# A change to a kernel

A Trainium2 kernel in raw Bass for eight cores. Each change is traced through the code before it is run; then its result is given, and at the end why.

## The inputs

From the reference program:

~~~python
kernel_name = 'mk_decoder_preln_d1_seqx_r4_973a48'
~~~

The reference program's inputs, by name, type and shape, before any split over the cores:

~~~text
x: float32 [8, 512, 256]
ctx_1024: float32 [8, 512, 256]
L0_attn_W_in: float32 [768, 256]
L0_attn_W_out: float32 [256, 256]
L0_attn_f_w1: float32 [2, 64, 1]
L0_attn_f_b1: float32 [2, 64]
L0_attn_f_w2: float32 [2, 256, 64]
L0_attn_f_b2: float32 [2, 256]
L0_xattn_ifgate_w: float32 [16, 768]
L0_xattn_ifgate_b: float32 [16]
L0_xattn_outnorm_w: float32 [256]
L0_ffn_W1: float32 [1024, 256]
L0_ffn_b1: float32 [1024]
L0_ffn_W2: float32 [256, 1024]
L0_ffn_b2: float32 [256]
~~~

## The kernel

This version passes the check below. Parts that the changes do not touch are left out, as marked.

~~~python
from contextlib import ExitStack
import numpy as np
from concourse import mybir
F32 = mybir.dt.float32
F32R = mybir.dt.float32r
BF16 = mybir.dt.bfloat16
ALU = mybir.AluOpType
ACT = mybir.ActivationFunctionType
AX_X = mybir.AxisListType.X
P = 128
CORES = 8
L, D = 512, 256
NT = L // P
KT = D // P
HALF = L // 2
ORDER, HID = 2, 64
NFFT = 2 * L
FJ = 4
WORKED = (1, 0, 2, 3)
MATS = 12
NS = 2 * FJ
FC = NS * P
LN_EPS = 1e-5
NH, DH = 8, 32
HT = P // DH
CAP = 15.0
DEN_EPS, RMS_EPS = 5e-5, 1e-6
V1 = DH + 1
HV = NH * V1
GV = HT * V1
PAIRS = (NT - 1) * NT // 2
NEN = PAIRS + (NT - 1) + NT
NEG = -1e30
FF = 1024
FT = FF // P
Q_EPS = 1e-5
ROUND = 1.5 * 2.0**23
X3_BANKS = ((3, 7), (6, 2))
TWINS = NH // 2
DECAYS = 2 * TWINS
DECAY_BANKS = tuple((3, 7, 6)[n % 3] for n in range(DECAYS))
POOL_DECAYS = (7,)
EXPONENT_MASKED = (2, 6, 7)
BOUND = 1e30
UNFOLDED = (1, 2, 0, 3)
PROJECTED_BANKS = (0, 1, 2, 6)
SCORE_BANKS = (0, 1, 4, 5)
VECTOR_SCORES = (0, 1, 6, 7)
SCALAR_SCORES = (2, 3, 4, 5)
POOL_MASKED = (2, 3)
FF_STEPS = 2 * FT
FF_BANKS = (0, 1, 3, 7)
RESULTS = (slice(0, 2), slice(2, 3), slice(3, 4))
FF_AHEAD = 4
def second_folds(j, cs):
    return ((cs + j) % 2,) if j < FJ // 2 else (0, 1)
def matrix(j, cs):
    return 2 * j + cs if j < FJ // 2 else FJ + 4 * (j - FJ // 2) + 2 * cs
def conv_tokens(t):
    return slice(t * P, (t + 1) * P) if t < NT // 2 else slice((NT - 1 - t) * P, (NT - t) * P)
def gated_tokens(t):
    n = conv_tokens(t)
    return n if t < NT // 2 else slice(L - 1 - n.start, L - 1 - n.stop, -1)
# ... lines 64 to 89 left out
def tables():
# ... lines 91 to 101 left out
    mask = np.tile(np.where(s <= t, 0.0, NEG), (1, 2)).astype(np.float32)
# ... lines 103 to 112 left out
    def __init__(self, eng, sem):
        self.eng, self.sem, self.n = eng, sem, 0
    def mark(self, ins):
        self.n += 1
        ins.then_inc(self.sem, 1)
    def then(self, ins):
        self.mark(ins)
        self.eng.wait_ge(self.sem, self.n)
def decoder_layer(nc, t_in, c_in, out):
    main = ExitStack()
    with main:
        def put(stack, name, shape, dt=F32):
            return stack.enter_context(nc.sbuf_tensor(name, shape, dt))
        def sb(name, shape, dt=F32):
            return put(main, name, shape, dt)
        def sem(name):
            return main.enter_context(nc.semaphore(name))
        bank = [main.enter_context(nc.psum_tensor(f"bank{i}", [P, 512], F32)) for i in range(8)]
# ... lines 131 to 135 left out
        stats = sb("stats", [P, 3, NT, 6])
        mv = sb("mv", [P, 3, NT, 2])
        var = sb("var", [P, 3, NT])
        rstd = sb("rstd", [P, 3, NT])
        half = sb("half", [P, NT])
        rounder = sb("rounder", [P, 1])
        ident = sb("ident", [P, P])
        identb = sb("identb", [P, P], BF16)
        ones = sb("ones", [P, P])
        awake = sb("awake", [P, L], BF16)
        onesrow = sb("onesrow", [NH, L])
        win = sb("win", [P, KT, 3 * D])
        wout = sb("wout", [P, KT, D])
        wg = sb("wg", [P, 6, 2 * NH])
        wkv = sb("wkv", [P, KT, 2 * NH])
        gb = sb("gb", [1, 2 * NH])
        gain = sb("gain", [P, D])
        gain1 = sb("gain1", [P, D])
        b1c = sb("b1c", [P, FT])
        b2c = sb("b2c", [P, D])
        w1n = sb("w1n", [P, KT * FF])
        w2n = sb("w2n", [P, FT * D])
        w1q = sb("w1q", [P, KT * FF], F32R)
        w2q = sb("w2q", [P, FT * D], F32R)
        qsum = sb("qsum", [P, 2])
        qden = sb("qden", [P, 2])
        qrec = sb("qrec", [P, 2])
        ctx = sb("ctx", [P, NT, D])
        k_t = sb("k_t", [P, KT, L])
        k_z = sb("k_z", [P, HT, KT, L])
        cv = sb("cv", [P, NT, NH, V1])
# ... lines 167 to 207 left out
        q_t = put(pb, "q_t", [P, KT, L])
# ... lines 209 to 238 left out
        x3h = put(pc, "x3h", [P, KT, L], F32R)
        x3l = put(pc, "x3l", [P, KT, L], F32R)
        ff = put(pc, "ff", [P, 4, HALF])
        ffh = put(pc, "ffh", [P, 4, HALF], F32R)
        ffl = put(pc, "ffl", [P, 4, HALF], F32R)
        pc.close()
        own_v, own_p = sem("own_v"), sem("own_p")
        s_ldx = [sem(f"s_ldx{i}") for i in range(2)]
        s_ldf, s_ldsum, s_lddif, s_ldw2, s_win, s_fwd, s_inv, s_wout = (sem(n) for n in (
            "s_ldf", "s_ldsum", "s_lddif", "s_ldw2", "s_win", "s_fwd", "s_inv", "s_wout"))
        s_ctx, s_keys, s_gate, s_w1, s_w2, s_late, s_causal, s_cast, s_out = (sem(n) for n in (
            "s_ctx", "s_keys", "s_gate", "s_w1", "s_w2", "s_late", "s_causal", "s_cast", "s_out"))
        s_awake, s_ident, s_kzero = (sem(n) for n in ("s_awake", "s_ident", "s_kzero"))
        s_ldb2, s_ldfs, s_fb0, s_fixed, s_biased = (sem(n) for n in ("s_ldb2", "s_ldfs", "s_fb0", "s_fixed", "s_biased"))
        s_wkv, s_gain, s_floor = sem("s_wkv"), sem("s_gain"), sem("s_floor")
        s_feat, s_silu, s_fold = sem("s_feat"), sem("s_silu"), sem("s_fold")
        s_midp, s_mid, s_fs, s_fsa, s_fsv, s_filt, s_filta = (sem(n) for n in (
            "s_midp", "s_mid", "s_fs", "s_fsa", "s_fsv", "s_filt", "s_filta"))
        s_var, s_rstd = sem("s_var"), sem("s_rstd")
        s_xn, s_tp, s_xt, s_xtv, s_xf = sem("s_xn"), sem("s_tp"), sem("s_xt"), sem("s_xtv"), sem("s_xf")
        s_vp, s_va, s_vv = sem("s_vp"), sem("s_va"), sem("s_vv")
        s_f, s_m, s_fu, s_specc, s_specs, s_first, s_b = (sem(n) for n in (
            "s_f", "s_m", "s_fu", "s_specc", "s_specs", "s_first", "s_b"))
        s_e1, s_e2 = sem("s_e1"), sem("s_e2")
        s_gm, s_gmp, s_vsum, s_v1 = sem("s_gm"), sem("s_gmp"), sem("s_vsum"), sem("s_v1")
        s_g2p, s_g2 = sem("s_g2p"), sem("s_g2")
        s_minus, s_eo, s_v2, s_v2p, s_op, s_res = (sem(n) for n in ("s_minus", "s_eo", "s_v2", "s_v2p", "s_op", "s_res"))
        s_gathered = sem("s_gathered")
        s_qs, s_qp, s_qr, s_qa, s_qc, s_quant = (sem(n) for n in ("s_qs", "s_qp", "s_qr", "s_qa", "s_qc", "s_quant"))
        s_qn, s_qtp, s_qt, s_qtv, s_gp, s_th = (sem(n) for n in ("s_qn", "s_qtp", "s_qt", "s_qtv", "s_gp", "s_th"))
        s_fabs, s_fexp, s_fln, s_gi, s_lsg, s_rowi, s_rowf = (sem(n) for n in (
            "s_fabs", "s_fexp", "s_fln", "s_gi", "s_lsg", "s_rowi", "s_rowf"))
        s_sc, s_sca, s_scv, s_scm, s_aw, s_awh, s_mx, s_ms, s_split, s_aw0 = (sem(n) for n in (
            "s_sc", "s_sca", "s_scv", "s_scm", "s_aw", "s_awh", "s_mx", "s_ms", "s_split", "s_aw0"))
        s_ek, s_ent, s_en, s_vs, s_st, s_bd, s_ip, s_in = (sem(n) for n in (
            "s_ek", "s_ent", "s_en", "s_vs", "s_st", "s_bd", "s_ip", "s_in"))
        s_dx, s_ed, s_pm, s_pmp, s_pv, s_num, s_numa, s_sq, s_ng = (sem(n) for n in (
            "s_dx", "s_ed", "s_pm", "s_pmp", "s_pv", "s_num", "s_numa", "s_sq", "s_ng"))
# ... lines 277 to 280 left out
        def wait_weighed(eng, n):
            pooled = sum(m <= n for m in POOL_DECAYS)
            if pooled:
                eng.wait_ge(s_pmp, pooled)
            eng.wait_ge(s_pm, n + 1 - pooled)
        def wait_scored(eng, h):
            if h in VECTOR_SCORES:
                eng.wait_ge(s_scv, VECTOR_SCORES.index(h) + 1)
            elif h in POOL_MASKED:
                eng.wait_ge(s_scm, POOL_MASKED.index(h) + 1)
            else:
                eng.wait_ge(s_sca, SCALAR_SCORES.index(h) + 1)
        def weighed(n):
            i, h = n // TWINS, 2 * (n % TWINS)
            two, hs = slice(i * HALF, (i + 1) * HALF), slice(h, h + 2)
            return pmat[:, hs, two], sc[:, hs, two], edec[:, hs]
        @block.sync
        def _(sp):
            sp.dma_start(fwb[:].rearrange("p a n -> p (a n)"), t_in["f_wb"].partition_broadcast(P)).then_inc(s_ldf, 16)
            sp.dma_start(time[:], c_in["time"]).then_inc(s_ldf, 16)
            sp.dma_start(sums[:], c_in["sums"]).then_inc(s_ldsum, 16)
            x = t_in["x"].rearrange("(i t p) d -> i p t d", i=2, p=P)
            for i in range(2):
                sp.dma_start(res[:, 2 * i:2 * i + 2], x[i]).then_inc(s_ldx[i], 16)
            sp.dma_start(diffs[:], c_in["diffs"]).then_inc(s_lddif, 16)
            for o in range(ORDER):
                rows = slice(o * HID, (o + 1) * HID)
                sp.dma_start(fw2[rows], t_in["f_w2b"][o, rows]).then_inc(s_ldw2, 16)
            sp.dma_start(win[:], t_in["w_in_t"].rearrange("(k p) n -> p k n", p=P)).then_inc(s_win, 16)
            sp.dma_start(fwd[:], c_in["fwd"]).then_inc(s_fwd, 16)
            sp.dma_start(inv[:], c_in["inv"]).then_inc(s_inv, 16)
            sp.dma_start(w1n[:].rearrange("p (k n) -> p k n", k=KT),
                         t_in["w1_t"].rearrange("(k p) n -> p k n", p=P)).then_inc(s_w1, 16)
            sp.dma_start(w2n[:].rearrange("p (f n) -> p f n", f=FT),
                         t_in["w2_t"].rearrange("(f p) n -> p f n", p=P)).then_inc(s_w2, 16)
            sp.dma_start(wout[:], t_in["w_out_t"].rearrange("(k p) n -> p k n", p=P)).then_inc(s_wout, 16)
            sp.dma_start(wg[:], t_in["gate_t"].rearrange("(k p) n -> p k n", p=P)).then_inc(s_gate, 16)
            sp.dma_start(gb[:], t_in["gate_b"].unsqueeze(0)).then_inc(s_gate, 16)
            sp.dma_start(k_t[:], t_in["ctx_t"].rearrange("(k p) t -> p k t", p=P)).then_inc(s_keys, 16)
            sp.wait_ge(s_kzero, 1)
            for j in range(HT):
                rows = slice(j * DH, (j + 1) * DH)
                sp.dma_start(k_z[rows, j], t_in["ctx_t"].rearrange("(k p) t -> p k t", p=P)[rows]).then_inc(s_keys, 16)
            sp.dma_start(ctx[:], t_in["ctx"].rearrange("(t p) d -> p t d", p=P)).then_inc(s_ctx, 16)
            sp.dma_start(causal[:], c_in["causal"]).then_inc(s_causal, 16)
            sp.dma_start(heads[:], c_in["heads"]).then_inc(s_late, 16)
            sp.dma_start(gain[:], t_in["norm_w"].partition_broadcast(P)).then_inc(s_late, 16)
            sp.dma_start(b2c[:], t_in["b2"].partition_broadcast(P)).then_inc(s_late, 16)
            sp.dma_start(b1c[:], t_in["b1"].rearrange("(f p) -> p f", p=P),
                         allow_slow_non_contiguous=True).then_inc(s_late, 16)
            for i, tiles in enumerate(RESULTS):
                sp.wait_ge(s_ob, i + 1)
                sp.dma_start(out.rearrange("(t p) d -> p t d", p=P)[:, tiles], ob[:, tiles]).then_inc(s_out, 16)
            sp.wait_ge(s_out, 16 * len(RESULTS))
        @block.gpsimd
        def _(pool):
# ... lines 337 to 343 left out
            def inverse_root(n, i, two):
                pool.wait_ge(s_var, n)
                pool.tensor_tensor(rstd[:, i, two], var[:, i, two], half[:, 0:len(range(NT)[two])], ALU.pow).then_inc(s_rstd, 1)
            def spectrum(g):
                pool.wait_ge(s_m, g + 1)
                if g >= 2:
                    pool.wait_ge(s_b, g - 1)
                m = prod[:, g % 2]
                pool.tensor_tensor(spec[:, g % 2, 0], m[:, 0], m[:, 1], ALU.subtract).then_inc(s_specc, 1)
# ... lines 353 to 362 left out
            for j in range(FJ):
                spectrum(j)
            pool.wait_ge(s_gate, 32)
            pool.tensor_tensor(wkv[:], wg[:, KT:2 * KT], wg[:, 2 * KT:3 * KT], ALU.add).then_inc(s_wkv, 1)
            pool.wait_ge(s_gm, 1)
            pool.tensor_tensor(gm[:, 2], eo[:, 0], vg[:, 1, 1], ALU.mult).then_inc(s_gmp, 1)
# ... lines 369 to 374 left out
            pool.wait_ge(s_eo, 3)
            pool.wait_ge(s_g2, KT)
            n, to = conv_tokens(2), gated_tokens(2)
            own.then(pool.tensor_tensor(ypm[:, 1, :, n], eo[:, 0, :, n], eo[:, 1, :, n], ALU.subtract))
# ... lines 379 to 386 left out
            def masked(h):
                pool.wait_ge(s_sca, SCALAR_SCORES.index(h) + 1)
                pool.tensor_tensor(sc[:, h].rearrange("p (c t) -> p c t", c=NT), sc[:, h].rearrange("p (c t) -> p c t", c=NT),
                                   causal[:].unsqueeze(1).to_broadcast([P, NT, P]), ALU.mult).then_inc(s_scm, 1)
            pool.wait_ge(s_causal, 16)
            masked(2)
# ... lines 393 to 403 left out
            def weighted(c):
                i0 = c * (c + 1) // 2
                w = en[:, i0:i0 + c + 1].unsqueeze(3).to_broadcast([P, c + 1, NH, V1])
                pool.tensor_tensor(vs[:, i0:i0 + c + 1], cv[:, 0:c + 1], w, ALU.mult).then_inc(s_vs, 1)
            def weigh_all(n0, n1):
                for n in range(n0, n1):
                    if n in POOL_DECAYS:
                        pool.wait_ge(s_ed, n + 1)
                        wait_scored(pool, 2 * (n % TWINS))
                        wait_scored(pool, 2 * (n % TWINS) + 1)
                        to, score, decay = weighed(n)
                        pool.tensor_tensor(to, score, decay, ALU.mult).then_inc(s_pmp, 1)
# ... lines 416 to 419 left out
            pool.tensor_scalar(floor[:], en[:, PAIRS + NT - 1:NEN], DEN_EPS, None, ALU.add).then_inc(s_floor, 1)
            pool.wait_ge(s_num, 1)
            pool.wait_ge(s_numa, 1)
            pool.tensor_tensor(ng[:, 0:2], num[:, 0:2, :, 0:DH], gain1[:].rearrange("p (h e) -> p h e", h=NH).unsqueeze(1)
                               .to_broadcast([P, 2, NH, DH]), ALU.mult).then_inc(s_ng, 1)
            def residual_bias(i):
                two = slice(2 * i, 2 * i + 2)
                pool.tensor_tensor(rb[:, two], res3[:, two], b2c[:].unsqueeze(1).to_broadcast([P, 2, D]), ALU.add).then_inc(s_rb, 1)
            weigh_all(7, 8)
            inverse_root(5, 2, slice(0, 2))
# ... lines 430 to 434 left out
        def _(act):
            for o in range(ORDER):
                act.dma_start(fb2[:, o], t_in["f_w2b"][o, HID - o * HID].partition_broadcast(P)).then_inc(s_ldb2, 16)
            act.dma_start(fsum[:], c_in["fsum"]).then_inc(s_ldfs, 16)
            act.preload_act_table_set("silu_and_others")
# ... lines 440 to 451 left out
            act.activation(fspec[:, sines:FC:2], bank[0][:, HALF:L:2], ACT.Identity, bias=plus)
            act.activation(fspec[:, sines + 1:FC:2], bank[0][:, HALF + 1:L:2], ACT.Identity, bias=minus_).then_inc(s_fsa, 1)
            act.wait_ge(s_tp, 1)
            act.activation(xn_t[:, 0], bank[3][:], ACT.Copy).then_inc(s_xt, 1)
            def filter_copy(i, n, banks):
                act.wait_ge(s_filt, n)
                for o, where in enumerate(banks):
                    act.activation(filt[:, o, 2 * i:2 * i + 2], bank[where][:].rearrange("p (n d) -> p n d", d=D),
                                   ACT.Copy).then_inc(s_filta, 1)
            def magnitudes(i, wn):
                act.wait_ge((s_w1, s_w2)[i], 16)
                act.activation((ob, rb)[i][:].rearrange("p t d -> p (t d)").bitcast(BF16), wn[:], ACT.Abs, accum_out=qsum[:, i:i + 1]).then_inc(s_qs, 1)
            def values_gate(i, where):
                act.wait_ge(s_vp, i + 1)
                act.activation(vg[:, i // 2, 1], bank[where][:].rearrange("p (a d) -> p a d", a=2),
                               ACT.Copy).then_inc(s_va, 1)
# ... lines 468 to 471 left out
            def gate_copy(k):
                act.wait_ge(s_g2p, k + 1)
                act.activation(g2[:, k], bank[2 + k][:], ACT.Copy).then_inc(s_g2, 1)
            def second_differences(o):
                for pm in range(2):
                    act.wait_ge((s_b if pm else (s_e1, s_e2)[o]), (o + 1) * FJ if pm else 1)
                    if o == 0:
                        act.activation(minus[:, pm], bank[pm][:, D:2 * D], ACT.Copy).then_inc(s_minus, 1)
                    else:
                        act.activation(minus[:, pm].rearrange("p (k n) -> p k n", k=KT),
                                       bank[4 + pm][:].rearrange("p (k s n) -> p k s n", k=KT, s=2)[:, :, 1],
                                       ACT.Copy).then_inc(s_minus, 1)
            def first_slot(o):
                n = WORKED.index(0)
                g = o * FJ + n
                act.wait_ge(s_specc, g + 1)
                act.wait_ge(s_specs, g + 1)
                act.activation(spec[0:1, n % 2], prod[0:1, n % 2, 0:2], ACT.Copy).then_inc(s_first, 1)
            first_slot(0)
            magnitudes(0, w1n)
            second_differences(0)
            gate_copy(0)
            gate_copy(1)
            magnitudes(1, w2n)
            act.activation(identb[:], ident[:], ACT.Copy)
            def scale_round(i, wn):
                act.wait_ge(s_qr, i + 1)
                act.activation(wn[:], wn[:], ACT.Copy, bias=ROUND, scale=qrec[:, i:i + 1]).then_inc(s_qa, 1)
            def take_off(i, wn, wq):
                act.wait_ge(s_qc, i + 1)
                act.activation(wq[:], wn[:], ACT.Identity, bias=rounder[:]).then_inc(s_quant, 1)
            scale_round(0, w1n)
            first_slot(1)
            second_differences(1)
            scale_round(1, w2n)
            take_off(0, w1n, w1q)
            for i, t in enumerate(UNFOLDED):
                act.wait_ge(s_gathered, i + 1)
                act.activation(res2[:, t], bank[PROJECTED_BANKS[i]][:, 0:D], ACT.Copy).then_inc(s_res, 1)
            for i in range(2):
                act.wait_ge(s_qtp, 2 * i + 1)
                act.activation(q_t[:, 0, i * HALF:(i + 1) * HALF], bank[(6, 4)[i]][:, i * HALF:(i + 1) * HALF], ACT.Copy).then_inc(s_qt, 1)
            act.wait_ge(s_gp, 1)
            act.activation(th[:], bank[3][:, 0:NT * 2 * NH].rearrange("p (c n) -> p c n", c=NT), ACT.Tanh, scale=1.0 / CAP).then_inc(s_th, 1)
# ... lines 516 to 518 left out
            act.wait_ge(s_fexp, 1)
            act.activation(fln[:], fexp[:], ACT.Ln, bias=ones[:, 0:1]).then_inc(s_fln, 1)
            def scores(h):
                act.wait_ge(s_sc, h + 1)
                act.activation(sc[:, h], bank[SCORE_BANKS[h % HT]][:], ACT.Copy, scale=float(DH) ** -0.5).then_inc(s_sca, 1)
            scores(2)
            act.wait_ge(s_aw, 1)
            for c in range(2):
                act.activation(aw2[2 * DH * c:2 * DH * c + NH],
# ... lines 528 to 537 left out
            def decays(n):
                act.wait_ge(s_dx, n + 1)
                if n >= TWINS:
                    wait_weighed(act, n - TWINS)
                h = 2 * (n % TWINS)
                act.activation(edec[:, h:h + 2].rearrange("p h t -> p (h t)"), bank[DECAY_BANKS[n]][:], ACT.Exp).then_inc(s_ed, 1)
# ... lines 544 to 556 left out
            def squares(n, tiles):
                if n:
                    act.wait_ge(s_num, n)
                return act.activation(sq[:, tiles], num[:, tiles, :, 0:DH], ACT.Square)
            act.wait_ge(s_pv, 1)
            act.activation(num[:, 0], bank[4][:, 0:HV].rearrange("p (h e) -> p h e", h=NH), ACT.Copy).then_inc(s_numa, 1)
            act.wait_ge(s_numa, 1)
            squares(0, slice(0, 1)).then_inc(s_sq, 1)
            act.wait_ge(s_ent, 2)
# ... lines 566 to 568 left out
            def guess(i):
                two = slice(2 * i, 2 * i + 2)
                act.wait_ge(s_rms, i + 1)
                act.activation(tiny[:, 5, two], tiny[:, 4, two], ACT.Ln).then_inc(s_rln, 1)
                act.wait_ge(s_rln, i + 1)
                act.activation(tiny[:, 6, two], tiny[:, 5, two], ACT.Exp, scale=-0.5).then_inc(s_rf, 1)
# ... lines 575 to 578 left out
            def upper(i):
                two = slice(i * HALF, (i + 1) * HALF)
                for k in range(KT):
                    act.wait_ge(s_xp, 2 * i + k + 1)
                    act.activation(x3h[:, k, two], bank[X3_BANKS[i][k]][:, two], ACT.Copy).then_inc(s_xh, 1)
# ... lines 584 to 588 left out
            for n in range(FF_STEPS):
# ... lines 590 to 596 left out
                if n == 1:
                    guess(1)
                act.activation(ff[:, n % 4], bank[b][:, 0:HALF], ACT.Relu, bias=b1c[:, f:f + 1]).then_inc(s_fr, 1)
        @block.tensor
        def _(pe):
            def stay_awake(n, where):
                for _ in range(n):
                    pe.matmul(bank[where][:], awake[:, 0:P], awake[:], start=True, stop=True)
# ... lines 605 to 610 left out
            last.then_inc(s_fs, 1)
            pe.matmul(bank[2][:, 0:2], feat[:, 4], time[:, 7:9], start=True, stop=True).then_inc(s_midp, 1)
            pe.wait_ge(s_lddif, 16)
            for i in range(2):
                pe.matmul(bank[1][:], fold[:, 1, i], diffs[:, i], start=(i == 0), stop=False, skip_group_check=True)
            nyquist = bank[1][:, HALF:HALF + 2]
            for i in range(2):
                pe.matmul(nyquist, fold[:, 0, i], sums[:, i, L:L + 2], start=False, stop=False, skip_group_check=True)
            pe.matmul(nyquist, feat[:, 4], time[:, 9:11], start=False, stop=True, skip_group_check=True).then_inc(s_fs, 1)
            def filters(i, banks):
                for n in range(2 * i, 2 * i + 2):
                    for o, where in enumerate(banks):
                        rows = slice(o * HID, (o + 1) * HID)
                        last = pe.matmul(bank[where][:, (n % 2) * D:(n % 2 + 1) * D], fspec[rows, n * P:(n + 1) * P], fw2[rows],
                                         start=True, stop=True, tile_position=(rows.start, 0))
                last.then_inc(s_filt, 1)
# ... lines 627 to 649 left out
            def forward(o, n):
                g, j = o * FJ + n, WORKED[n]
                if g >= 2:
                    pe.wait_ge(s_fu, g - 1)
                for cs in (1, 0) if o else (0, 1):
                    if o and n == 0:
                        pe.wait_ge(s_v1, 2 - part(j, cs))
                    folds = second_folds(j, cs)
                    for i, u in enumerate(folds):
                        last = pe.matmul(bank[6 + g % 2][:, cs * D:(cs + 1) * D], fwd[:, matrix(j, cs) + i],
                                         (vf2 if o else vg[:, :, 0])[:, part(j, cs), u], start=(i == 0), stop=(i == len(folds) - 1))
                last.then_inc(s_f, 1)
            def part(j, cs):
                return cs if j < FJ // 2 else 1 - cs
            def backward1(n):
# ... lines 665 to 667 left out
                for cs in range(2) if j < FJ // 2 else (1, 0):
                    pe.wait_ge(s_specs if cs else s_specc, n + 1)
                    for i, u in enumerate(second_folds(j, cs)):
                        last = pe.matmul(bank[part(j, cs)][:, u * D:(u + 1) * D], inv[:, matrix(j, cs) + i],
# ... lines 672 to 676 left out
            def backward2(n):
# ... lines 678 to 680 left out
                for cs in range(2) if j < FJ // 2 else (1, 0):
                    pe.wait_ge(s_specs if cs else s_specc, FJ + n + 1)
                    folds, m = second_folds(j, cs), matrix(j, cs)
                    for k in range(KT):
# ... lines 685 to 691 left out
            def gate2(k):
                for c in range(KT):
                    last = pe.matmul(bank[2 + k][:], win[:, c, 2 * D + k * P:2 * D + (k + 1) * P], xn_t[:, c],
                                     start=(c == 0), stop=(c == KT - 1))
                last.then_inc(s_g2p, 1)
            def magnitude(i, where):
                pe.wait_ge(s_qs, i + 1)
                pe.matmul(bank[where][:, 0:2], ones[:], qsum[:, i:i + 1].to_broadcast([P, 2]), start=True, stop=True).then_inc(s_qp, 1)
            pe.wait_ge(s_va, 2)
            pe.wait_ge(s_vv, 2)
# ... lines 702 to 704 left out
            forward(0, 1)
            filters(1, (2, 3))
            pe.wait_ge(s_filta, 4)
            filters(3, (4, 5))
            pe.wait_ge(s_inv, 16)
            backward1(0)
            forward(0, 2)
            backward1(1)
            forward(0, 3)
            backward1(2)
            backward1(3)
            pe.wait_ge(s_biased, 2 * ORDER)
            gate2(0)
            gate2(1)
            magnitude(0, 4)
            def gates(q, c):
                src, w = (q_t, wg) if q else (k_t, wkv)
                for k in range(KT):
                    last = pe.matmul(bank[3][:, c * 2 * NH:(c + 1) * 2 * NH], src[:, k, c * P:(c + 1) * P], w[:, k],
                                     start=False, stop=(q and k == KT - 1),
                                     skip_group_check=True)
                return last
            pe.wait_ge(s_g2, KT)
            pe.wait_ge(s_wkv, 1)
            pe.wait_ge(s_keys, 16 * (1 + HT))
            pe.wait_ge(s_gate, 32)
            pe.matmul(bank[3][:, 0:NT * 2 * NH], onesrow[0:1, 0:P], gb[0:1].unsqueeze(1).to_broadcast([1, NT, 2 * NH]),
                      start=True, stop=False, skip_group_check=True)
            gates(False, 0)
            forward(1, 0)
            forward(1, 1)
            for c in range(1, NT):
                gates(False, c)
            magnitude(1, 2)
            forward(1, 2)
            pe.wait_ge(s_qr, 1)
            backward2(0)
            forward(1, 3)
            for j in range(1, FJ):
                backward2(j)
            pe.wait_ge(s_wout, 16)
            pe.wait_ge(s_qr, 2)
            pe.wait_ge(s_fu, 2 * FJ)
            for i, t in enumerate(UNFOLDED):
                pe.matmul(bank[PROJECTED_BANKS[i]][:, 0:D], ident[:], res[:, t], start=True, stop=False)
            for i, t in enumerate(UNFOLDED):
                if t == 2:
                    pe.wait_ge(s_v2p, 1)
# ... lines 753 to 755 left out
                    last = pe.matmul(bank[PROJECTED_BANKS[i]][:, 0:D], v2[:, k, t * P:(t + 1) * P], wout[:, k],
                                     start=False, stop=(k == KT - 1))
                last.then_inc(s_op, 1)
            stay_awake(9, 7)
            for i, t in enumerate(UNFOLDED):
                pe.wait_ge(s_qn, i + 1)
                for k in range(KT):
                    last = pe.transpose(bank[(6, 4)[t // 2] + k][:, t * P:(t + 1) * P], qn[:, t, k * P:(k + 1) * P], ident[:])
                    if i >= 2:
                        last.then_inc(s_qtp, 1)
            stay_awake(1, 2)
            for i in range(2):
                pe.wait_ge(s_qt, i + 1)
                pe.wait_ge(s_qtv, i + 1)
                for c in range(2 * i, 2 * i + 2):
                    last = gates(True, c)
            last.then_inc(s_gp, 1)
            def scores(h):
                if h - HT in VECTOR_SCORES:
                    pe.wait_ge(s_scv, VECTOR_SCORES.index(h - HT) + 1)
                elif h >= HT:
                    pe.wait_ge(s_sca, SCALAR_SCORES.index(h - HT) + 1)
                for c in range(NT):
                    t = slice(c * P, (c + 1) * P)
                    last = pe.matmul(bank[SCORE_BANKS[h % HT]][:, t], k_z[:, h % HT, h // HT, t], q_t[:, h // HT, t],
                                     start=True, stop=True)
                last.then_inc(s_sc, 1)
            def rows(src, where):
                for c in range(NT):
                    last = pe.transpose(bank[where][0:NH, c * P:(c + 1) * P], src[:, c], ident[:])
                return last
# ... lines 787 to 792 left out
            pe.wait_ge(s_lsg, 1)
            rows(lsg, 2).then_inc(s_rowf, 1)
            for h in range(3, NH):
                scores(h)
            def decay(n):
                i = n // TWINS
                if n >= 3:
                    pe.wait_ge(s_ed, n - 2)
                if n == 0:
                    pe.wait_ge(s_aw0, 1)
                    pe.wait_ge(s_split, 2)
                for e in range(2):
                    h, out_ = 2 * (n % TWINS) + e, bank[DECAY_BANKS[n]][:, e * HALF:(e + 1) * HALF]
                    if n in EXPONENT_MASKED:
                        pe.matmul(out_, identb[:], mask[:], start=True, stop=False, skip_group_check=True)
                    pe.matmul(out_, aw2[:, i], pick[:, h].rearrange("p c s -> p (c s)"), start=n not in EXPONENT_MASKED, stop=False,
                              skip_group_check=True)
                    last = pe.matmul(out_, pick[:, h, 0], mx2[:, i * HALF:(i + 1) * HALF], start=False, stop=True,
                                     skip_group_check=True)
                last.then_inc(s_dx, 1)
            def remainders(n0, n1):
                for n in range(n0, n1):
                    last = pe.transpose(bank[2][:, n * NH:(n + 1) * NH], ek[:, n], ident[0:NH, 0:NH])
                last.then_inc(s_ent, 1)
            def states(i):
                for k in range(KT):
                    for c in ((0,), (1, 2))[i]:
                        for j in range(c + 1):
                            last = pe.matmul(bank[k][:, c * GV:(c + 1) * GV], ctx[:, j, k * P:(k + 1) * P],
                                             vs[:, c * (c + 1) // 2 + j].rearrange("p h e -> p (h e)")[:, k * GV:(k + 1) * GV],
                                             start=(j == 0), stop=(j == c))
                    last.then_inc(s_st, 1)
            def query_states(i):
                for k in range(KT):
                    pe.wait_ge(s_bd, KT * i + k + 1)
                    for c in ((1,), (2, 3))[i]:
                        last = pe.matmul(bank[k][:, (c - 1) * GV:c * GV], q_t[:, k, c * P:(c + 1) * P], bd[:, k, c - 1],
                                         start=True, stop=True)
                    last.then_inc(s_ip, 1)
            def values(c, hs=range(NH)):
                if c == 2:
                    pe.wait_ge(s_ed, TWINS + 2)
                for h in hs:
                    if h % 2 == 0:
                        wait_weighed(pe, TWINS * (c // 2) + h // 2)
                    last = pe.matmul(bank[(4, 5, 6, 2)[c]][:, h * V1:(h + 1) * V1], pmat[:, h, c * P:(c + 1) * P], cv[:, c, h],
                                     start=True, stop=True)
                if h == NH - 1:
                    last.then_inc(s_pv, 1)
            def tokens_up(i):
                for t in range(2 * i, 2 * i + 2):
                    pe.wait_ge(s_x3, t + 1)
                    for k in range(KT):
                        last = pe.transpose(bank[X3_BANKS[i][k]][:, t * P:(t + 1) * P], x3[:, t, k * P:(k + 1) * P], ident[:])
                        if t % 2 == 1:
                            last.then_inc(s_xp, 1)
            pe.wait_ge(s_cast, 32)
            decay(0)
            decay(1)
            pe.wait_ge(s_ek, 1)
            remainders(0, PAIRS)
            decay(2)
            decay(3)
            decay(4)
            pe.wait_ge(s_ctx, 16)
            pe.wait_ge(s_sca, len(SCALAR_SCORES))
            pe.wait_ge(s_scv, len(VECTOR_SCORES))
            pe.wait_ge(s_vs, 1)
            states(0)
            values(0)
            pe.wait_ge(s_ek, 2)
            remainders(PAIRS, NEN)
            query_states(0)
            decay(5)
            values(1)
            decay(6)
            decay(7)
            pe.wait_ge(s_vs, 3)
            pe.wait_ge(s_in, KT)
            states(1)
            values(2)
            values(3, range(HT))
            query_states(1)
            pe.wait_ge(s_ed, DECAYS)
            tokens_up(0)
            values(3, range(HT, NH))
            def hidden(*tiles):
                for a, part_ in enumerate((x3h, x3l)):
                    for n in tiles:
                        i, f = n // FT, n % FT
                        two = slice(i * HALF, (i + 1) * HALF)
                        if a == 0 and n >= 4:
                            pe.wait_ge(s_fr, n - 3)
                        if f == 0:
                            pe.wait_ge((s_xh, s_xl)[a], (i + 1) * KT)
                        for k in range(KT):
                            last = pe.matmul(bank[FF_BANKS[n % 4]][:, 0:HALF], w1q[:, k * FF + f * P:k * FF + (f + 1) * P],
                                             part_[:, k, two], start=(k == 0 and a == 0), stop=(k == KT - 1 and a == 1))
                        if a == 1:
                            last.then_inc(s_fp, 1)
            def project(n):
                i, f = n // FT, n % FT
                pe.wait_ge(s_fr, n + 1)
                for a in range(2):
                    if a == 1:
                        pe.wait_ge(s_fl, n + 1)
                    for t in range(2):
                        last = pe.matmul(bank[4 + i][:, t * D:(t + 1) * D], (ffh, ffl)[a][:, n % 4, t * P:(t + 1) * P],
                                         w2q[:, f * D:(f + 1) * D], start=(f == 0 and a == 0 and t == 0),
                                         stop=(f == FT - 1 and a == 1), skip_group_check=True)
                last.then_inc(s_fo, 1)
            pe.wait_ge(s_quant, 2)
            pe.wait_ge(s_in, 2 * KT)
            hidden(0, 1)
            hidden(2)
            hidden(3)
            for n in range(FF_AHEAD, FT):
                hidden(n)
                project(n - FF_AHEAD)
            for n in range(FT - FF_AHEAD, FT - 2):
                project(n)
            tokens_up(1)
            project(FT - 2)
            project(FT - 1)
            hidden(FT, FT + 1)
            for n in range(FT + 2, FT + FF_AHEAD):
                hidden(n)
            for n in range(FT + FF_AHEAD, FF_STEPS):
                hidden(n)
                project(n - FF_AHEAD)
            for n in range(FF_STEPS - FF_AHEAD, FF_STEPS):
                project(n)
        @block.vector
        def _(dve):
            own = Own(dve, own_v)
# ... lines 928 to 936 left out
            def aggregate(i, tiles):
                dve.wait_ge(own_v, own.n)
                for t in range(NT)[tiles]:
                    last = dve.bn_aggr(mv[:, i, t], stats[:, i, t])
                own.mark(last)
            def variances(i, tiles):
                dve.tensor_scalar(var[:, i, tiles], mv[:, i, tiles, 1], LN_EPS, None, ALU.add).then_inc(s_var, 1)
            def token_stats(i, src, tiles):
                for t in range(tiles.start, tiles.stop):
                    last = dve.bn_stats(stats[:, i, t], src[:, t])
                own.mark(last)
                aggregate(i, tiles)
                dve.wait_ge(own_v, own.n)
                variances(i, tiles)
            def normalise(n, i, src, dst, done, two):
                dve.wait_ge(s_rstd, n)
                for t in range(NT)[two]:
                    dve.tensor_scalar(dst[:, t], src[:, t], mv[:, i, t, 0:1], rstd[:, i, t:t + 1],
                                      ALU.subtract, ALU.mult).then_inc(done, 1)
# ... lines 956 to 978 left out
            def values_copy(i):
                dve.wait_ge(s_vp, i + 1)
                dve.tensor_copy(vg[:, i // 2, 0], bank[i][:].rearrange("p (a d) -> p a d", a=2)).then_inc(s_vv, 1)
            values_copy(1)
            values_copy(3)
            def biased_cosines():
                dve.wait_ge(s_ldb2, 16 * ORDER)
                dve.wait_ge(s_filt, 3)
                for o in range(ORDER):
                    dve.tensor_tensor(filt[:, o, 2:4], bank[2 + o][:].rearrange("p (n d) -> p n d", d=D),
                                      fb2[:, o:o + 1].to_broadcast([P, 2, D]), ALU.add).then_inc(s_biased, 1)
            def biased_sines():
                dve.wait_ge(s_ldfs, 16)
                dve.wait_ge(s_filt, 4)
                for o in range(ORDER):
                    for n in range(2):
                        last = dve.scalar_tensor_tensor(filt[:, o, FJ + 2 + n], fb2[:, o], fsum[:, n:n + 1],
                                                        bank[4 + o][:, n * D:(n + 1) * D], ALU.mult, ALU.add)
                    last.then_inc(s_biased, 1)
            def products(o, n):
# ... lines 999 to 1012 left out
                m = prod[:, g % 2]
                dve.tensor_tensor(m[:, 0:2], both, filt[:, o, j:j + FJ + 1:FJ], ALU.mult).then_inc(s_m, 1)
                dve.tensor_tensor(m[:, 2], xs, filt[:, o, j], ALU.mult)
                dve.tensor_tensor(m[:, 3], xc, filt[:, o, FJ + j], ALU.mult).then_inc(s_fu, 1)
                dve.wait_ge(s_fu, g + 1)
                if g >= 2:
                    dve.wait_ge(s_b, g - 1)
                dve.tensor_tensor(spec[:, g % 2, 1], m[:, 2], m[:, 3], ALU.add).then_inc(s_specs, 1)
            def scale(i, where):
                dve.wait_ge(s_qp, i + 1)
                own.then(dve.tensor_scalar(qden[:, i:i + 1], bank[where][:, 0:1], 1.0 / (FF * D), Q_EPS, ALU.mult, ALU.add))
                dve.reciprocal(qrec[:, i:i + 1], qden[:, i:i + 1]).then_inc(s_qr, 1)
            def clip(i, wn):
                dve.wait_ge(s_qa, i + 1)
                dve.tensor_scalar(wn[:], wn[:], ROUND + 1.0, ROUND - 1.0, ALU.min, ALU.max).then_inc(s_qc, 1)
            def unfold(plus, minus, near, far):
                own.mark(dve.tensor_tensor(near, plus, minus, ALU.add))
                own.then(dve.tensor_tensor(far, plus, minus, ALU.subtract))
            def unfold_tokens(pm):
                dve.wait_ge(s_minus, pm + 1)
                unfold(bank[pm][:, 0:D], minus[:, pm], eo[:, pm, 0], eo[:, pm, 1])
            def unfold_channels(pm, far):
                n = slice(HALF - 1, P - 1, -1) if far else slice(0, P)
                dve.tensor_tensor(eo[:, pm, :, n], bank[4 + pm][:].rearrange("p (k s n) -> p k s n", k=KT, s=2)[:, :, 0],
                                  minus[:, pm].rearrange("p (k n) -> p k n", k=KT),
                                  ALU.subtract if far else ALU.add).then_inc(s_eo, 1)
            def joined(t):
                n = conv_tokens(t)
                own.mark(dve.tensor_tensor(ypm[:, t // 2, :, n], eo[:, 0, :, n], eo[:, 1, :, n], ALU.add if t < 2 else ALU.subtract))
            def gated(t):
                n, to = conv_tokens(t), gated_tokens(t)
                dve.tensor_tensor(v2[:, :, to], ypm[:, t // 2, :, n], g2[:, :, to], ALU.mult).then_inc(s_v2, 1)
            def fold_again(pm):
                dve.tensor_tensor(vf2[:, pm, 0], eo[:, pm, 0], eo[:, pm, 1], ALU.add)
                dve.tensor_tensor(vf2[:, pm, 1], eo[:, pm, 0], eo[:, pm, 1], ALU.subtract).then_inc(s_v1, 1)
# ... lines 1048 to 1073 left out
            dve.wait_ge(s_minus, 4)
            dve.wait_ge(s_g2, KT)
            unfold_channels(1, True)
            dve.wait_ge(s_eo, 3)
# ... lines 1078 to 1088 left out
            def gather(i):
                t = UNFOLDED[i]
                dve.wait_ge(s_op, i + 1)
                dve.bn_stats(stats[:, 1, t], bank[PROJECTED_BANKS[i]][:, 0:D]).then_inc(s_gathered, 1)
# ... lines 1093 to 1107 left out
            for i in range(2):
                dve.wait_ge(s_qtp, 2 * i + 2)
                dve.tensor_copy(q_t[:, 1, i * HALF:(i + 1) * HALF], bank[(7, 5)[i]][:, i * HALF:(i + 1) * HALF]).then_inc(s_qtv, 1)
            clip(1, w2n)
            def scores(h):
                dve.wait_ge(s_sc, h + 1)
                dve.scalar_tensor_tensor(sc[:, h].rearrange("p (c t) -> p c t", c=NT),
                                         bank[SCORE_BANKS[h % HT]][:].rearrange("p (c t) -> p c t", c=NT), float(DH) ** -0.5,
                                         causal[:].unsqueeze(1).to_broadcast([P, NT, P]), ALU.mult, ALU.mult).then_inc(s_scv, 1)
            dve.wait_ge(s_causal, 16)
            dve.wait_ge(s_th, 1)
# ... lines 1119 to 1145 left out
            def own_heads(i):
                cs = (slice(0, 1), slice(1, 3))[i]
                for k in range(KT):
                    dve.wait_ge(s_st, KT * i + k + 1)
                    dve.tensor_tensor(bd[:, k, cs], bank[k][:, cs.start * GV:cs.stop * GV].rearrange("p (c e) -> p c e", e=GV),
                                      heads[:].unsqueeze(1).to_broadcast([P, cs.stop - cs.start, GV]), ALU.mult).then_inc(s_bd, 1)
            def from_states(i):
                cs = (slice(0, 1), slice(1, 3))[i]
                for k in range(KT):
                    dve.wait_ge(s_ip, KT * i + k + 1)
                    hs = slice(k * HT, (k + 1) * HT)
                    w = en[:, PAIRS + cs.start:PAIRS + cs.stop, hs].unsqueeze(3).to_broadcast([P, cs.stop - cs.start, HT, V1])
                    dve.tensor_tensor(inter[:, cs, hs], bank[k][:, cs.start * GV:cs.stop * GV].rearrange(
                        "p (c h e) -> p c h e", h=HT, e=V1), w, ALU.mult).then_inc(s_in, 1)
                dve.wait_ge(s_in, KT * (i + 1))
            def numerators(c):
                dve.wait_ge(s_pv, c + 1)
                dve.tensor_tensor(num[:, c], bank[(4, 5, 6, 2)[c]][:, 0:HV].rearrange("p (h e) -> p h e", h=NH),
                                  inter[:, c - 1], ALU.add).then_inc(s_num, 1)
            size, den, d2, ms, v, _, y, f = (tiny[:, i] for i in range(8))
            def denominators(two):
                total = num[:, two, :, DH]
                own.then(dve.scalar_tensor_tensor(size[:, two], total, -1.0, total, ALU.mult, ALU.max))
                own.then(dve.scalar_tensor_tensor(den[:, two], size[:, two], DEN_EPS, floor[:, two], ALU.add, ALU.max))
                own.mark(dve.scalar_tensor_tensor(d2[:, two], den[:, two], RMS_EPS, den[:, two], ALU.mult, ALU.mult))
            def mean_squares(i, two):
                left = slice(1, 2) if i == 0 else two
                dve.wait_ge(s_sq, i + 2)
                own.then(dve.tensor_reduce(ms[:, left], sq[:, left], AX_X, ALU.add))
                dve.scalar_tensor_tensor(v[:, two], ms[:, two], 1.0 / DH, d2[:, two], ALU.mult, ALU.add).then_inc(s_rms, 1)
            def refine(i, two):
                dve.wait_ge(s_rf, i + 1)
                own.then(dve.tensor_tensor(ms[:, two], y[:, two], y[:, two], ALU.mult))
                own.then(dve.scalar_tensor_tensor(ms[:, two], ms[:, two], -0.5, v[:, two], ALU.mult, ALU.mult))
                own.then(dve.scalar_tensor_tensor(f[:, two], ms[:, two], 1.5, y[:, two], ALU.add, ALU.mult))
            def add_heads(i, two):
                dve.wait_ge(s_ng, i + 1)
                own.then(dve.tensor_tensor(hout[:, two], ng[:, two], f[:, two].unsqueeze(3).to_broadcast([P, 2, NH, DH]), ALU.mult))
                own.then(dve.tensor_tensor(res3[:, two], res2[:, two], hout[:, two].rearrange("p t h e -> p t (h e)"), ALU.add))
                token_stats(2, res3, two)
            def lower(i):
                two = slice(i * HALF, (i + 1) * HALF)
                for k in range(KT):
                    dve.wait_ge(s_xh, 2 * i + k + 1)
                    dve.tensor_tensor(x3l[:, k, two], bank[X3_BANKS[i][k]][:, two], x3h[:, k, two].bitcast(F32),
                                      ALU.subtract).then_inc(s_xl, 1)
            def hidden_lower(n0, n1):
                for n in range(n0, n1):
                    dve.wait_ge(s_fr, n + 1)
                    dve.tensor_tensor(ffl[:, n % 4], ff[:, n % 4], ffh[:, n % 4].bitcast(F32), ALU.subtract).then_inc(s_fl, 1)
            def result(tiles):
                i = tiles.start // 2
                dve.wait_ge(s_rb, i + 1)
                dve.wait_ge(s_fo, (i + 1) * FT)
                n = slice((tiles.start - 2 * i) * D, (tiles.stop - 2 * i) * D)
                dve.tensor_tensor(ob[:, tiles], rb[:, tiles], bank[4 + i][:, n].rearrange("p (t d) -> p t d", d=D),
                                  ALU.add).then_inc(s_ob, 1)
            low, high = slice(0, 2), slice(2, 4)
            def weigh_all(n0, n1):
                for n in range(n0, n1):
                    if n not in POOL_DECAYS:
                        dve.wait_ge(s_ed, n + 1)
                        wait_scored(dve, 2 * (n % TWINS))
                        wait_scored(dve, 2 * (n % TWINS) + 1)
                        to, score, decay = weighed(n)
                        dve.scalar_tensor_tensor(to, decay, BOUND, score, ALU.min, ALU.mult).then_inc(s_pm, 1)
# ... lines 1212 to 1255 left out
def kernel(x, ctx_1024, L0_attn_W_in, L0_attn_W_out, L0_attn_f_w1, L0_attn_f_b1, L0_attn_f_w2, L0_attn_f_b2,
# ... lines 1257 to 1272 left out
    dram = lambda name, a, kind="ExternalInput": nc.dram_tensor(name, a.shape, mybir.dt.from_np(a.dtype), kind=kind).ap()
    t_in = {n: dram(f"in_{n}_dram", a) for n, a in per_core[0].items()}
    c_in = {n: dram(f"table_{n}_dram", a) for n, a in consts.items()}
    out = nc.dram_tensor("out_0_dram", (L, D), F32, kind="ExternalOutput").ap()
# ... lines 1277 to 1282 left out
~~~

## The check

Each version is built for the chip and then run in the instruction-level simulator with its race detector on. The run must end, and the outputs must be finite and agree with the reference within bounds. A version can fail by a data race, a semaphore race, a deadlock, NaN or inf, wrong values, a read of memory that it has not written, or a refusal by the build. The simulator fills memory that was never written with NaN and refuses most reads of bytes that still belong to an earlier tile. The race detector takes semaphore waits and drains, with what follows from them, as order. Queue order serves between TensorE's matmuls and transposes, except in the row-tile case below; on another engine it does not order a compute instruction's write after an earlier compute instruction's read, whatever the distance. It also counts as data races, when nothing orders them, two engines on one PSUM bank and 32-partition quadrant, reads included; two matmuls from different row tiles of one tiling mode into one bank and quadrant; and two Pool instructions in which different Q7 cores both read or both write the same 16 partitions, the cores being counted from each operand's start partition. A wait on an engine's compute instruction covers its earlier compute instructions. Most reads of SBUF or PSUM bytes last written under another tensor's name are refused, padding included.

## Change 1, to the kernel above

~~~diff
--- before.py
+++ after.py
@@ -148,7 +148,8 @@
         wout = sb("wout", [P, KT, D])
         wg = sb("wg", [P, 6, 2 * NH])
         wkv = sb("wkv", [P, KT, 2 * NH])
-        gb = sb("gb", [1, 2 * NH])
+        gb = sb("gb", [2 * NH, 1])
+        kvt = sb("kvt", [2 * NH, L])
         gain = sb("gain", [P, D])
         gain1 = sb("gain1", [P, D])
         b1c = sb("b1c", [P, FT])
@@ -251,6 +252,7 @@
         s_awake, s_ident, s_kzero = (sem(n) for n in ("s_awake", "s_ident", "s_kzero"))
         s_ldb2, s_ldfs, s_fb0, s_fixed, s_biased = (sem(n) for n in ("s_ldb2", "s_ldfs", "s_fb0", "s_fixed", "s_biased"))
         s_wkv, s_gain, s_floor = sem("s_wkv"), sem("s_gain"), sem("s_floor")
+        s_kvp, s_kvt = sem("s_kvp"), sem("s_kvt")
         s_feat, s_silu, s_fold = sem("s_feat"), sem("s_silu"), sem("s_fold")
         s_midp, s_mid, s_fs, s_fsa, s_fsv, s_filt, s_filta = (sem(n) for n in (
             "s_midp", "s_mid", "s_fs", "s_fsa", "s_fsv", "s_filt", "s_filta"))
@@ -315,7 +317,7 @@
                          t_in["w2_t"].rearrange("(f p) n -> p f n", p=P)).then_inc(s_w2, 16)
             sp.dma_start(wout[:], t_in["w_out_t"].rearrange("(k p) n -> p k n", p=P)).then_inc(s_wout, 16)
             sp.dma_start(wg[:], t_in["gate_t"].rearrange("(k p) n -> p k n", p=P)).then_inc(s_gate, 16)
-            sp.dma_start(gb[:], t_in["gate_b"].unsqueeze(0)).then_inc(s_gate, 16)
+            sp.dma_start(gb[:], t_in["gate_b"].unsqueeze(1), allow_slow_non_contiguous=True).then_inc(s_gate, 16)
             sp.dma_start(k_t[:], t_in["ctx_t"].rearrange("(k p) t -> p k t", p=P)).then_inc(s_keys, 16)
             sp.wait_ge(s_kzero, 1)
             for j in range(HT):
@@ -492,6 +494,9 @@
             second_differences(0)
             gate_copy(0)
             gate_copy(1)
+            act.wait_ge(s_gate, 32)
+            act.wait_ge(s_kvp, 1)
+            act.activation(kvt[:], bank[5][0:2 * NH, :], ACT.Identity, bias=gb[:, 0:1]).then_inc(s_kvt, 1)
             magnitudes(1, w2n)
             act.activation(identb[:], ident[:], ACT.Copy)
             def scale_round(i, wn):
@@ -717,24 +722,25 @@
             gate2(0)
             gate2(1)
             magnitude(0, 4)
-            def gates(q, c):
-                src, w = (q_t, wg) if q else (k_t, wkv)
+            def gates(c):
                 for k in range(KT):
-                    last = pe.matmul(bank[3][:, c * 2 * NH:(c + 1) * 2 * NH], src[:, k, c * P:(c + 1) * P], w[:, k],
-                                     start=False, stop=(q and k == KT - 1),
-                                     skip_group_check=True)
+                    last = pe.matmul(bank[3][:, c * 2 * NH:(c + 1) * 2 * NH], q_t[:, k, c * P:(c + 1) * P], wg[:, k],
+                                     start=False, stop=(k == KT - 1), skip_group_check=True)
                 return last
-            pe.wait_ge(s_g2, KT)
             pe.wait_ge(s_wkv, 1)
             pe.wait_ge(s_keys, 16 * (1 + HT))
-            pe.wait_ge(s_gate, 32)
-            pe.matmul(bank[3][:, 0:NT * 2 * NH], onesrow[0:1, 0:P], gb[0:1].unsqueeze(1).to_broadcast([1, NT, 2 * NH]),
-                      start=True, stop=False, skip_group_check=True)
-            gates(False, 0)
+            for k in range(KT):
+                last = pe.matmul(bank[5][0:2 * NH, :], wkv[:, k], k_t[:, k], start=(k == 0), stop=(k == KT - 1))
+            last.then_inc(s_kvp, 1)
+            pe.wait_ge(s_fu, FJ)
+            stay_awake(4, 7)
             forward(1, 0)
             forward(1, 1)
-            for c in range(1, NT):
-                gates(False, c)
+            pe.wait_ge(s_g2, KT)
+            pe.wait_ge(s_kvt, 1)
+            for c in range(NT):
+                pe.matmul(bank[3][:, c * 2 * NH:(c + 1) * 2 * NH], kvt[:, c * P:(c + 1) * P], ident[0:2 * NH, 0:2 * NH],
+                          start=(c == 0), stop=False, skip_group_check=True)
             magnitude(1, 2)
             forward(1, 2)
             pe.wait_ge(s_qr, 1)
@@ -768,7 +774,7 @@
                 pe.wait_ge(s_qt, i + 1)
                 pe.wait_ge(s_qtv, i + 1)
                 for c in range(2 * i, 2 * i + 2):
-                    last = gates(True, c)
+                    last = gates(c)
             last.then_inc(s_gp, 1)
             def scores(h):
                 if h - HT in VECTOR_SCORES:
@@ -846,6 +852,9 @@
                         last = pe.transpose(bank[X3_BANKS[i][k]][:, t * P:(t + 1) * P], x3[:, t, k * P:(k + 1) * P], ident[:])
                         if t % 2 == 1:
                             last.then_inc(s_xp, 1)
+            pe.wait_ge(s_rowf, 1)
+            pe.wait_ge(s_aw, 1)
+            stay_awake(10, 2)
             pe.wait_ge(s_cast, 32)
             decay(0)
             decay(1)
@@ -864,13 +873,18 @@
             remainders(PAIRS, NEN)
             query_states(0)
             decay(5)
+            pe.wait_ge(s_numa, 1)
+            stay_awake(1, 4)
             values(1)
+            stay_awake(1, 4)
             decay(6)
             decay(7)
             pe.wait_ge(s_vs, 3)
             pe.wait_ge(s_in, KT)
             states(1)
+            stay_awake(1, 4)
             values(2)
+            stay_awake(1, 4)
             values(3, range(HT))
             query_states(1)
             pe.wait_ge(s_ed, DECAYS)
@@ -906,9 +920,12 @@
             hidden(0, 1)
             hidden(2)
             hidden(3)
+            pe.wait_ge(s_num, NT - 1)
             for n in range(FF_AHEAD, FT):
                 hidden(n)
                 project(n - FF_AHEAD)
+                if n < FT - 2:
+                    stay_awake(3, 6)
             for n in range(FT - FF_AHEAD, FT - 2):
                 project(n)
             tokens_up(1)
~~~

### Trace

**Step 1. Inventory in diff order.**
- `gb` becomes [16,1]. New `kvt` is [16,512] F32, 2048 B per partition.
- New semaphores are `s_kvp` and `s_kvt`.
- The `gb` DMA source becomes `unsqueeze(1)`, still on `s_gate`.
- ACT gains waits on `s_gate` 32 and `s_kvp` 1, then an Identity from bank 5 partitions 0:16 into `kvt`, between `gate_copy(1)` and `magnitudes(1, w2n)`.
- PE: `gates` handles only `q_t`. The bias matmul is removed. The key product goes to bank 5, `stay_awake(4, 7)` follows a wait on `s_fu` 4, and four identity matmuls go to bank 3. The `s_g2` wait moves later and PE's own `s_gate` wait is gone.
- PE: waits on `s_rowf` 1 and `s_aw` 1, then `stay_awake(10, 2)`.
- PE: wait on `s_numa` 1, then four single `stay_awake(1, 4)`.
- PE: wait on `s_num` 3, then `stay_awake(3, 6)` for n = 4, 5.

**Step 2. Shapes and arithmetic.** `wkv[:, k]` is [128,16] stationary and `k_t[:, k]` is [128,512] moving, so the output is [16,512]: one full bank, partitions 0:16. ACT adds `gb[:, 0:1]`, one value per gate, which is now the partition. `kvt[:, c*P:(c+1)*P]` is [16,128], and with `ident[0:16, 0:16]` it gives [128,16]. That is the c-th block of keys plus bias in the old layout. All operands are F32 at partition 0. ACT may read PSUM, and its bias is a per-partition SBUF operand. The sum matches the old bias + kv + q.

**Step 3. Accumulation bits in bank 3.** c=0 has `start=True`, which clears the whole bank on all four quadrants and sets columns 0:16. c=1, 2, 3 have `start=False` on clear bits, so each overwrites its 16 columns and sets them. The Trainium skill's PSUM page describes exactly this idiom for groups with disjoint columns. Later `gates(c)` adds with `start=False`. Does anything with `start=True` hit bank 3 between? `magnitude(1, 2)` uses bank 2, forwards use 6 and 7, backward2's reader shows 4 and 5, projections use 0, 1, 2, 6, `stay_awake(9, 7)` uses 7, transposes 6, 7, 4, 5, and `stay_awake(1, 2)` bank 2. The partial sums survive.

**Step 4. Bank 5 around the key product.** Earlier writer: `filters(3, (4, 5))`. Reader: `biased_sines`, whose increments bring `s_biased` to 2 + 2 = 4. PE waits `2 * ORDER` = 4 before `gate2(0)`, so those reads are finished. The next writer is backward2, issued after `pe.wait_ge(s_kvt, 1)`, so the ACT read is finished too. Meanwhile DVE's `scale(0, 4)` reads bank 4, a different bank. The bits of bank 5 were already set by the filters in the old version, so backward2's partly unseen start flags inherit an equivalent state.

**Step 5. Removed `s_gate` wait.** `gates(c)` reads `wg[:, k]`, loaded by DMA. PE waits `s_wkv` 1, incremented by Pool after `pool.wait_ge(s_gate, 32)`. Both DMAs total 32, so that order follows to PE. `gb` is read only by ACT in the printed code, behind its own wait for 32. `k_t` is behind `s_keys` 80, all five DMAs.

**Step 6. Moved `s_g2` wait.** Bank 3 was read by `gate_copy(1)` and bank 2 by `gate_copy(0)`. The new bank 3 writes and `magnitude(1, 2)` both come after `s_g2` 2. `forward(1, 0)` and `forward(1, 1)` touch only 6 and 7.

**Step 7. Could the ACT insertion form a cycle?** ACT needs `s_kvp`. PE reaches it after `magnitude(0, 4)`, which needs `s_qs` 1 from `magnitudes(0, w1n)`, earlier on ACT. `s_wkv` needs Pool's four spectra and these need only the first-order products and backward1. `s_minus` and `s_g2` are incremented before the ACT insertion, so DVE can produce `s_v1` for `forward(1, 0)`. `magnitude(1, 2)` needs `s_qs` 2, after `kvt`, and PE has already issued the key product. No cycle.

**Step 8. `stay_awake(4, 7)`.** Bank 7 held g=3. `s_fu` 4 comes from its last product, and a wait on it covers DVE's earlier reads. Those products depend on no later PE work. `forward(1, 1)` then starts bank 7 afresh.

**Step 9. `stay_awake(10, 2)`.** The last write was `rows(lsg, 2)`. Is every reader finished at `s_aw` 1? The reading lines (DVE 1119 to 1145) are left out. The name order suggests DVE takes the row from bank 2 before forming `aw`, and a wait on `s_aw` covers earlier DVE instructions. A later reader of the raw row is possible but not printed. `remainders(0, PAIRS)` overwrites bank 2 afterwards. For a cycle: ACT waits `s_aw` before writing `aw2`, which `decay(0)` needs through `s_split`, and all scores are already issued. The new wait asks for nothing later than what was already required.

**Step 10. `s_numa` and bank 4.** `values(0)` wrote bank 4 and ACT's copy to `num[:, 0]` reads it, signalling `s_numa`. Score readers finished at the waits before `states(0)`. `numerators(c)` uses `inter[:, c - 1]`, so it serves c = 1 to 3, not bank 4. Later use of bank 4 is `project(0)` with a start flag, so all four dummy matmuls are harmless to data.
Can ACT reach the copy? It needs `s_pv` 1, already issued. If the left-out ACT lines 544 to 556 called `decays(6)` before it, PE would be stuck, since `decay(6)` is issued after this wait. The `s_ent` 2 wait following the copy matches PE's order `values(0)`, `remainders`, `decay(5)`, which suggests the later decays follow. The call itself is not printed, so this remains a small risk.

**Step 11. `s_num` 3 and bank 6.** Increments: `numerators` 1, 2, 3 give 3. `numerators(2)` is bank 6's reader; ACT's reading of decay 5 ended at `s_ed` 6. Could DVE be behind PE's later FF work before `numerators(3)`? ACT performs `guess(1)` before the Relu of n=1, and `guess(1)` needs `s_rms` 2, which rests on the upper tiles' numerators. So they precede `s_fr` 2, and only `hidden_lower(0, 1)` could come before them. That needs `hidden(0)`, issued before the wait. No cycle. Dummy writes at n=4, 5 precede `tokens_up(1)`, the next use of bank 6, on the same in-order PE.

**Step 12. Space and semaphores.** Growth is about 2 KiB and the total cannot be formed from the printed lines. Printed semaphores number under the 256 on the core, of which some are reserved.

**Step 13. Weighing.** No printed line gives a fault. The riskiest new access is `stay_awake(10, 2)` over the `lsg` rows, ordered by `pe.wait_ge(s_aw, 1)`. Second is the possible cycle at `s_numa`, resting on left-out ACT lines. The key-gate rewrite closes through `s_biased`, `s_kvp`, `s_kvt` and the single start flag. The forecast is that the version passes.

Verdict before the run: it passes the check (chance of passing: 82 in 100).

### Result

The version passed the check.

## Why change 1 passed

A near version produced NaN or inf:

~~~text
NonfiniteError: dt.float32@bank3_set:[[512, 128], [1, 512]]_acted has 20 nonfinite elements, 0.030517578125%
~~~

From that version to this one:

~~~diff
--- before.py
+++ after.py
@@ -741,5 +741,5 @@
             for c in range(NT):
                 pe.matmul(bank[3][:, c * 2 * NH:(c + 1) * 2 * NH], kvt[:, c * P:(c + 1) * P], ident[0:2 * NH, 0:2 * NH],
-                          start=True, stop=False, skip_group_check=True)
+                          start=(c == 0), stop=False, skip_group_check=True)
             magnitude(1, 2)
             forward(1, 2)
~~~

The easiest place to break was the sixteen-column blocks that share `bank[3]`. By the Trainium skill's PSUM page, a start flag clears the written-bits of the whole bank in the quadrants written, keeps the data, and a later matmul without it overwrites where the bit is clear. In the passing code `start=(c == 0)` clears once. The blocks for c = 1, 2, 3 then set their own columns, so all 64 columns still have their bits set when `gates(c)` arrives with `start=False`, and the query product is added to keys plus bias.

The near version's `start=True` clears at every c. After c = 3 only columns 48:64 have bits set. For c = 0, 1, 2 the k = 0 matmul of `gates(c)` overwrites the key-and-bias part, and k = 1 adds only to the query part. Gates of three token tiles are then wrong.

The message names an activation reading all 512 columns of bank 3, with 20 of 65,536 elements nonfinite. That is likely the `ACT.Exp` in `decays`, whose `DECAY_BANKS` include bank 3, overflowing on exponents built from those gates. Which decay it was is not printed. The rule comes from the skill page; the message shows only the symptom.

On a chip. No chip run of this version is shown, and a pass in the simulator leaves that open.

The trace in hindsight. The forecast was right, and step 3 decided it: one clear, disjoint columns, nothing else starting in bank 3 before `gates(c)`. Step 4 is false in "The bits of bank 5 were already set by the filters": `filters(3, (4, 5))` starts columns 0:256 and then 256:512, so the second start leaves 0:256 clear. The key product leaves all 512 set in quadrant 0, so the state inherited by the partly unseen `backward2` differs; the pass shows no harm from it. Steps 9, 10 and 11 leaned on left-out ACT or DVE lines; the pass settles the bank 2 reader, the `s_numa` cycle and the `s_num` cycle in the simulator.

To carry over. When several matmul groups fill disjoint columns of one PSUM bank in the same quadrants and later matmuls add to them, check that only the first carries the start flag, and recount the written-bits after each start.
